# A change to a kernel

A Trainium2 kernel in raw Bass. Each change is traced through the code before it is run; then its result is given, and at the end why.

## The inputs

From the reference program:

~~~python
kernel_name = 'mk_conv_preact_d2_conv_nchw256_r4_c5e8cd'
~~~

The reference program's inputs, by name, type and shape:

~~~text
x: float32 [32, 64, 28, 28]
L0_conv_w1: float32 [256, 64, 3, 3]
L0_conv_bn1_scale: float32 [256]
L0_conv_bn1_bias: float32 [256]
L0_conv_bn1_mean: float32 [256]
L0_conv_bn1_var: float32 [256]
L0_conv_w2: float32 [256, 64, 3, 3]
L0_conv_bn2_scale: float32 [256]
L0_conv_bn2_bias: float32 [256]
L0_conv_bn2_mean: float32 [256]
L0_conv_bn2_var: float32 [256]
L0_conv_lambdas: float32 [4]
L1_conv_masks: float32 [8, 128, 128]
L1_conv_conv_w: float32 [1, 3, 7, 7]
L1_conv_in_gamma: float32 [64]
L1_conv_in_beta: float32 [64]
~~~

## The kernel

This version passes the check below. Parts that the changes do not touch are left out, as marked.

~~~python
from contextlib import ExitStack
import numpy as np
import concourse.bass as bass
from concourse import mybir
ALU = mybir.AluOpType
ACT = mybir.ActivationFunctionType
AX_X = mybir.AxisListType.X
F32 = mybir.dt.float32
BF16 = mybir.dt.bfloat16
F16 = mybir.dt.float16
P = 128
B, C, H, W = 32, 64, 28, 28
HW = H * W
HALF = HW // 2
RH = H // 2
TOP = RH + 1
NT = B // 2
G = 4
PW = W + 2
PAD = (H + 2) * PW
KS = 9
CH = 4
CP = CH * W
NJ = H // CH
MB, MH, MW = 8, 128, 128
KW = 7
NCH = 3
EPS = 1e-5
# ... lines 29 to 38 left out
K_RH = K_FIRST
K_ID = K_RH + H
# ... lines 41 to 43 left out
K_RW = K_SEL + 64
K_N = K_RW + CH * CP
Q_SCALE, Q_BIAS, Q_MEAN, Q_VAR, Q_LAM, Q_GAMMA, Q_BETA, Q_N = 0, 4, 8, 12, 16, 18, 19, 20
CLEARED = 5
BIG = 1024
LOW = 512 - HALF
AT_GROUP = 496
AT_ATT = 392
def wait(eng, sem, count):
    if count > 0:
        eng.wait_ge(sem, count)
def has(t):
    return 0 <= t < NT
def build(nc, x, w1, w2, par, scale1, masks, band_w, cst, out):
    x_v = x.rearrange("(t i) c h w -> t (i c) (h w)", i=2)
    out_v = out.rearrange("(t i) c h w -> t (i c) (h w)", i=2)
# ... lines 60 to 63 left out
    with ctx:
        def sb(name, shape, dt):
            return ctx.enter_context(nc.sbuf_tensor(name, shape, dt))
        def sem(name):
            return ctx.enter_context(nc.semaphore(name))
        X = sb("X", [P, NT, HW], F32)
# ... lines 70 to 72 left out
        round1 = sb("round1", [P, HW], F32)
        first = sb("first", [P, 2, HW], F16)
        round2 = sb("round2", [P, 2, HW], F16)
        gate0 = sb("gate0", [P, 2, HW], F16)
        S2 = sb("S2", [P, 2, 2, PAD], F16)
        RD = sb("RD", [P, 2, 2, 2, HW], F16)
        acc0 = sb("acc0", [P, 2, HW], F32)
        mask_b = sb("mask_b", [P, 2, HW], F32)
        att_b = sb("att_b", [P, 2, HW], F32)
# ... lines 82 to 87 stand in the diff
        veps = sb("veps", [P, 2, NT], F32)
        nm1 = sb("nm1", [P, NT], F32)
        ve1 = sb("ve1", [P, NT], F32)
        r1 = sb("r1", [P, NT], F32)
        nmr1 = sb("nmr1", [P, NT], F32)
        dm2 = sb("dm2", [P, NT], F32)
        b1 = sb("b1", [P, NT], F32)
        nm2 = sb("nm2", [P, NT], F32)
        ve2 = sb("ve2", [P, NT], F32)
        r2 = sb("r2", [P, NT], F32)
        nmr2 = sb("nmr2", [P, NT], F32)
        ve3 = sb("ve3", [P, NT], F32)
        r3 = sb("r3", [P, NT], F32)
        nsc3 = sb("nsc3", [P, NT], F32)
        sc3 = sb("sc3", [P, NT], F32)
        bi3 = sb("bi3", [P, NT], F32)
# ... lines 104 to 108 left out
        cs = sb("cs", [P, K_N], F32)
# ... lines 110 to 125 left out
        part = sb("part", [P, 3, 2], BF16)
# ... lines 127 to 129 left out
        g5 = sb("g5", [P, 2], F32)
        ng5 = sb("ng5", [P, 1], F32)
        mhalf = sb("mhalf", [P, 8], F32)
# ... lines 133 to 150 left out
        big = [ctx.enter_context(nc.psum_tensor(f"big{i}", [P, BIG], F32)) for i in range(3)]
        small = [ctx.enter_context(nc.psum_tensor(f"small{i}", [P, 512], F32)) for i in range(2)]
        SLOT = {"c2_0": 0, "c1_1": 0, "c1_0": 1, "y": 1, "c2_1": 2, "join": 2}
        def sums(name, first_half=0, halves=2):
            at = LOW + HALF * first_half
            return big[SLOT[name]][:, at:at + halves * HALF]
        def c1(t, q):
            return "c2_1" if t == 0 and q == 1 else f"c1_{q}"
        def inside(padded, row=0, rows=H):
            at = padded[:, PW + 1 + row * PW:PW + 1 + (row + rows - 1) * PW + W]
            return bass.AP(at.tensor, at.offset, [list(at.ap[0]), [PW, rows], [1, W]])
        def group1_at(n):
            a, z = BATCHES[n]
            at = AT_GROUP if n < 3 else AT_GROUP - 16
            return small[1 if n < 3 else 0][:, at:at + 2 * (z - a)]
        def group2_at():
            return small[0][:, AT_GROUP:AT_GROUP + 2]
        x_in = [sem(f"x_in{t}") for t in range(NT)]
        w1_in = [sem(f"w1_in{q}") for q in range(2)]
        w2_in, par_in, cst_in, mask_in, band_in = (
            sem(n) for n in ("w2_in", "par_in", "cst_in", "mask_in", "band_in"))
        cst_rest, row_in, half_ones = sem("cst_rest"), sem("row_in"), sem("half_ones")
        row_signed, row_spread, ones_ready = sem("row_signed"), sem("row_spread"), sem("ones_ready")
        top1, parted_top, gated_top = sem("top1"), sem("parted_top"), sem("gated_top")
        w1_signs, w1_ready, join_ready = sem("w1_signs"), sem("w1_ready"), sem("join_ready")
        scale_sign = sem("scale_sign")
        w2_signs, w2_sums, w2_flips, w2_ready, col_read = (
            sem(n) for n in ("w2_signs", "w2_sums", "w2_flips", "w2_ready", "col_read"))
        cleared, prep, prep_pow, bn1_ready = sem("cleared"), sem("prep"), sem("prep_pow"), sem("bn1_ready")
# ... lines 180 to 184 left out
        stats = [sem(f"stats{i}") for i in range(3)]
        local = [sem(f"local{i}") for i in range(3)]
        group1, group2 = sem("group1"), sem("group2")
        mean1, mean2 = sem("mean1"), sem("mean2")
        steps1, steps2 = sem("steps1"), sem("steps2")
        var1, var2 = sem("var1"), sem("var2")
        rstd1, rstd2, shift2 = sem("rstd1"), sem("rstd2"), sem("shift2")
        bias1, shift1, square1 = sem("bias1"), sem("shift1"), sem("square1")
# ... lines 193 to 195 left out
        conv2_done, rounded2, whole2, split = sem("conv2_done"), sem("rounded2"), sem("whole2"), sem("split")
        y_done, y_added, block_relu, x1_ready = (
            sem(n) for n in ("y_done", "y_added", "block_relu", "x1_ready"))
        mask_bc = [sem(f"mask_bc{i}") for i in range(2)]
        norm2, u_ready, turned, maxed, pooled, mask_col = (
            sem(n) for n in ("norm2", "u_ready", "turned", "maxed", "pooled", "mask_col"))
        att_done, sigm, att_stored = sem("att_done"), sem("sigm"), sem("att_stored")
        warm_ready, att_spread, picks_ready = sem("warm_ready"), sem("att_spread"), sem("picks_ready")
        att_bc = [sem(f"att_bc{i}") for i in range(2)]
        o_ready, o_last = sem("o_ready"), sem("o_last")
# ... lines 206 to 220 stand in the diff
            def load_x(t):
                if has(t):
                    sp.dma_start(X[:, t, :], x_v[t]).then_inc(x_in[t], 16)
            def load_mask(t):
                if not has(t):
                    return
                wait(sp, u_ready, t - 1)
                for i in range(2):
                    sp.dma_start(mask_b[64 * i:64 * i + 64, t % 2, :],
                                 m_dram[t * 2 + i].partition_broadcast(64)).then_inc(mask_bc[t % 2], 16)
            def store_attention(t):
                if has(t) and t % 2:
                    sp.wait_ge(sigm, t // 2 + 1)
                    sp.dma_start(a_group[t // 2], att_s[:, :]).then_inc(att_stored, 16)
            def load_attention(t):
                if not has(t):
                    return
                sp.wait_ge(att_stored, (t // 2 + 1) * 16)
                wait(sp, o_ready, t - 1)
                for i in range(2):
# ... lines 241 to 253 stand in the diff
                sp.dma_start(w1f[:, q, :], w1[q]).then_inc(w1_in[q], 16)
            sp.dma_start(w2f, w2).then_inc(w2_in, 16)
            load_x(1)
            sp.dma_start(cs[:, K_FIRST:K_N], cst[:, K_FIRST:K_N]).then_inc(cst_rest, 16)
            sp.dma_start(mfull, masks.rearrange("b h w -> h b w")).then_inc(mask_in, 16)
            load_x(2)
            load_x(3)
            sp.dma_start(band[:, :, :], band_w).then_inc(band_in, 16)
# ... lines 262 to 267 left out
            sp.wait_ge(mask_stored, 32)
# ... lines 269 to 273 left out
                    load_attention(k - 4)
                    load_attention(k - 3)
                store_out(k - 7)
# ... lines 277 to 285 stand in the diff
                flat = S2[:, :, :, :].rearrange("p a q n -> p (a q) n")
                inside = flat[:, :, 2 * PW - 1:2 * PW + 1]
                sides = bass.AP(inside.tensor, inside.offset, [list(inside.ap[0]), list(inside.ap[1]),
# ... lines 289 to 339 left out
            def power2(t):
                if not has(t):
                    return
                pool.wait_ge(var2, t + 1)
                pool.tensor_tensor(r2[:, t:t + 1], ve2[:, t:t + 1], mhalf[:, 0:1], ALU.pow).then_inc(rstd2, 1)
                pool.wait_ge(rstd2, t + 1)
                pool.tensor_tensor(nmr2[:, t:t + 1], nm2[:, t:t + 1], r2[:, t:t + 1], ALU.mult).then_inc(shift2, 1)
            def make_u(t):
                if has(t):
                    pool.wait_ge(norm2, t + 1)
                    pool.wait_ge(mask_bc[t % 2], (t // 2 + 1) * 32)
                    pool.tensor_tensor(o[:, t, :], o[:, t, :], mask_b[:, t % 2, :], ALU.mult).then_inc(u_ready, 1)
            def mask_column(t):
                if not has(t):
                    return
                if t == 0:
                    pool.wait_ge(mask_mix, 8)
                wait(pool, att_done, t // 2 - 1)
                pool.tensor_copy(red[:, t // 2 % 2, 2, 1:NJ + 1, 2 * (t % 2):2 * (t % 2) + 2].rearrange("p j b -> p b j"),
                                 mT[:, 2 * t:2 * t + 2, :]).then_inc(mask_col, 1)
            def attend(t):
                if has(t):
                    pool.wait_ge(u_ready, t + 1)
                    pool.wait_ge(att_bc[t % 2], (t // 2 + 1) * 32)
                    pool.tensor_tensor(o[:, t, :], o[:, t, :], att_b[:, t % 2, :], ALU.mult).then_inc(o_ready, 1)
            def add_x(t):
                if has(t):
                    pool.wait_ge(block_relu, t + 1)
                    pool.tensor_tensor(X[:, t, :], X[:, t, :], acc0[:, t % 2, :], ALU.add).then_inc(x1_ready, 1)
            def scale3(t):
                if not has(t):
                    return
                one = slice(t, t + 1)
                pool.wait_ge(local[2], t + 1)
                pool.tensor_scalar(ve3[:, one], mv[:, 2, t, 1:2], EPS, None, ALU.add).then_inc(var3, 1)
                pool.wait_ge(var3, t + 1)
                pool.tensor_tensor(r3[:, one], ve3[:, one], mhalf[:, 0:1], ALU.pow).then_inc(rstd3, 1)
                pool.wait_ge(rstd3, t + 1)
                pool.tensor_tensor(nsc3[:, one], r3[:, one], ng5[:, :], ALU.mult).then_inc(nscale3, 1)
                pool.wait_ge(nscale3, t + 1)
# ... lines 380 to 385 stand in the diff
                    pool.tensor_tensor(o[:, t, :], o[:, t, :], X[:, t, :], ALU.add).then_inc(fin_added, 1)
            pool.memset(mhalf[:, :], -0.5).then_inc(half_ready, 1)
            pool.memset(E[:, :, :], 0.0).then_inc(cleared, 1)
            pool.wait_ge(half_ready, 1)
            pool.wait_ge(prep, 1)
            pool.tensor_tensor(rs[:, :], pv[:, :], mhalf[:, 0:4], ALU.pow).then_inc(prep_pow, 1)
# ... lines 392 to 397 left out
            mix_weights()
            make_bias1(0)
            make_bias1(1)
# ... lines 401 to 407 stand in the diff
                last_sum(k - 7)
                power2(k - 1)
                mask_column(k - 1)
                if k in BATCH_STEP:
# ... lines 412 to 432 stand in the diff
                if not has(t):
                    return
                act.wait_ge(mean1, batch(t) + 1)
                wait(act, joined, t)
                act.activation(signs[:, :], X[:, t, :], ACT.Sign, bias=nm1[:, t:t + 1]).then_inc(signed, 1)
# ... lines 438 to 452 left out
            def round_sums1(t, q):
                act.wait_ge(conv1_done, t * 2 + q + 1)
                wait(act, whole1, t * 2 + q)
                act.activation(round1[:, :], sums(c1(t, q)), ACT.Copy, bias=ROUND, scale=1.0 / IMG)\
                   .then_inc(rounded1, 1)
                act.wait_ge(rounded1, t * 2 + q + 1)
                wait(act, parted1, t * 2 + q - 1)
                wait(act, gated0, t * 2 + q - 1)
                if t == 0:
                    act.activation(first[:, q, 0:TOP * W], round1[:, 0:TOP * W], ACT.Copy, bias=-ROUND)\
                       .then_inc(top1, 1)
                    act.activation(first[:, q, TOP * W:HW], round1[:, TOP * W:HW], ACT.Copy, bias=-ROUND)\
                       .then_inc(whole1, 1)
                    return
                act.activation(first[:, q, :], round1[:, :], ACT.Copy, bias=-ROUND).then_inc(whole1, 1)
            def round_sums2(t, hh):
                if not has(t):
                    return
                act.wait_ge(conv2_done, t * 2 + hh + 1)
                wait(act, whole2, t * 2 + hh - 1)
                wait(act, split, t * 2 + hh - 1)
                act.activation(round2[:, hh, :], sums(f"c2_{hh}"), ACT.Copy, bias=BASE - MID).then_inc(rounded2, 1)
            def move_back(t, hh):
                if not has(t):
                    return
                act.wait_ge(rounded2, t * 2 + hh + 1)
                wait(act, y_done, (t - 2) * 2 + hh + 1)
                act.activation(RD[:, t % 2, hh, 0, :], round2[:, hh, :], ACT.Copy, bias=-BASE).then_inc(whole2, 1)
            def relu_block(t):
                if has(t):
                    act.wait_ge(y_added, t + 1)
                    act.wait_ge(bias1, batch(t) + 1)
                    act.activation(acc0[:, t % 2, :], acc0[:, t % 2, :], ACT.Relu, bias=b1[:, t:t + 1])\
                       .then_inc(block_relu, 1)
            def normalise2(t):
                if has(t):
                    act.wait_ge(shift2, t + 1)
                    act.activation(o[:, t, :], X[:, t, :], ACT.Identity, bias=nmr2[:, t:t + 1],
                                   scale=r2[:, t:t + 1]).then_inc(norm2, 1)
            def sigmoid(t):
                if has(t) and t % 2:
                    act.wait_ge(att_done, t // 2 + 1)
                    wait(act, att_stored, t // 2 * 16)
                    act.activation(att_s[:, :], small[1][0:4 * NJ, AT_ATT:AT_ATT + CP], ACT.Sigmoid).then_inc(sigm, 1)
            def repeat_picks():
                act.wait_ge(cst_rest, 16)
                act.activation(picks[:, :, :], cs[0:4 * NJ, K_ID:K_ID + 4 * NJ].unsqueeze(2)
                               .to_broadcast([4 * NJ, 4 * NJ, 64]), ACT.Copy).then_inc(picks_ready, 1)
            def last_relu(t):
                if has(t):
# ... lines 503 to 508 stand in the diff
                   .then_inc(w1_signs, 1)
            act.dma_start(prm[:, :], par).then_inc(par_in, 16)
            act.dma_start(scale_row[:, :], scale1.unsqueeze(0)).then_inc(row_in, 16)
            act.wait_ge(half_ready, 1)
            act.activation(idle[:, :], mhalf[:, 0:4], ACT.Sign)
# ... lines 514 to 516 left out
            act.activation(scale_s[:, :], small[0][:, 0:2 * P], ACT.Copy).then_inc(scale_sign, 1)
# ... lines 518 to 522 left out
            act.activation(w2s[:, :, :].rearrange("p s o -> p (s o)"), w2f, ACT.Sign).then_inc(w2_signs, 1)
            for q in range(2):
# ... lines 525 to 562 stand in the diff
                    dve.wait_ge(x_in[t], 16)
                    stats_of(t, 0, X[:, t, :])
            def stats_x1(t):
                if has(t):
                    dve.wait_ge(x1_ready, t + 1)
# ... lines 568 to 578 stand in the diff
                dve.tensor_scalar(veps[:, n, a:z], ps[:, 1, :], EPS, None, ALU.add).then_inc(chain, 1)
                dve.tensor_tensor(dm[:, n, a:z], mv[:, n, a:z, 0], ps[:, 0, :], ALU.subtract).then_inc(chain, 1)
                dve.wait_ge(chain, 2 * count)
                if z - a == 1:
                    dve.scalar_tensor_tensor(ve[:, a:z], dm[:, n, a:z], dm[:, n, a:z], veps[:, n, a:z],
                                             ALU.mult, ALU.add).then_inc(var, 1)
                    return
                dve.tensor_tensor(dm2[:, a:z], dm[:, n, a:z], dm[:, n, a:z], ALU.mult).then_inc(square1, 1)
                dve.wait_ge(square1, count - 2)
                dve.tensor_tensor(ve[:, a:z], dm2[:, a:z], veps[:, n, a:z], ALU.add).then_inc(var, 1)
# ... lines 589 to 593 left out
            def terms2(t):
                if has(t):
                    dve.wait_ge(group2, t + 1)
                    group_terms(1, t, t + 1, group2_at(), nm2, ve2, mean2, steps2, t + 1, var2)
            def gates(t, q):
                row = TOP if t == 0 else 0
                at = row * W
# ... lines 601 to 603 left out
                ps = sums(c1(t, q))[:, at:HW]
# ... lines 605 to 611 left out
            def gates_top(q):
# ... lines 613 to 615 left out
                ps = sums(c1(0, q))[:, 0:n]
# ... lines 617 to 621 left out
            def split_sums(t, hh):
                if has(t):
                    dve.wait_ge(rounded2, t * 2 + hh + 1)
                    wait(dve, y_done, (t - 2) * 2 + hh + 1)
                    dve.scalar_tensor_tensor(RD[:, t % 2, hh, 1, :], round2[:, hh, :], BASE, sums(f"c2_{hh}"),
                                             ALU.subtract, ALU.subtract).then_inc(split, 1)
            def finish_block(t):
                if has(t):
                    dve.wait_ge(y_done, 2 * t + 2)
                    dve.wait_ge(rstd1, batch(t) + 1)
# ... lines 632 to 663 stand in the diff
                ins.then_inc(prep, 1)
                dve.wait_ge(prep, n_prep[0])
            def scales():
                dve.wait_ge(prep_pow, 1)
                link(dve.tensor_tensor(inv[:, :], prm[:, Q_SCALE:Q_SCALE + 4], rs[:, :], ALU.mult))
                link(dve.tensor_tensor(mshift[:, :], prm[:, Q_MEAN:Q_MEAN + 4], inv[:, :], ALU.mult))
# ... lines 670 to 756 left out
            flip_columns()
            keep_beta()
# ... lines 759 to 765 stand in the diff
                    stats_x(3)
                stats_x1(k - 1)
                if k == 1:
                    keep_mask_rows()
                reduce_chunks(k - 2, 0)
# ... lines 771 to 774 left out
                split_sums(k, 1)
# ... lines 776 to 780 left out
                terms2(k - 1)
# ... lines 782 to 787 left out
                    mix_masks()
                reduce_chunks(k - 2, 1)
# ... lines 790 to 813 stand in the diff
                a, z = BATCHES[n]
                pe.wait_ge(local[0], z)
                wait(pe, var1, n)
                if n >= 3:
                    k = next(k for k in BATCH_STEP if BATCH_STEP[k] == n)
                    wait(pe, pooled, 3 * (k - 1) - 4)
                    pe.wait_ge(var2, k - 1)
                pe.matmul(group1_at(n), cs[:, K_PAIR:K_PAIR + P],
                          mv[:, 0, a:z, :].rearrange("p t m -> p (t m)"), start=True, stop=True).then_inc(group1, 1)
            def group_2(t):
                if not has(t):
                    return
                pe.wait_ge(local[1], t + 1)
                wait(pe, pooled, 3 * t - 4)
                pe.matmul(group2_at(), cs[:, K_PAIR:K_PAIR + P], mv[:, 1, t, :], start=True, stop=True)\
                  .then_inc(group2, 1)
            def join(t):
# ... lines 831 to 838 left out
                for hh in range(2):
                    dst = small[hh][:, 0:HALF] if t == 1 else sums("join", hh, 1)
                    mm = pe.matmul(dst, join_w[:, :], signs[:, HALF * hh:HALF * (hh + 1)],
                                   start=True, stop=True)
                mm.then_inc(joined, 1)
            def window(row0, dy, dx, src):
                at = (row0 + dy) * PW + dx
                return bass.AP(src.tensor, src.offset + at, [list(src.ap[0]), [PW, RH], [1, W]])
            def conv1(t, q):
                pe.wait_ge(packed, t + 1)
                if q == 0:
                    wait(pe, y_added, t - 1)
                    wait(pe, gated, 2 * t - 1)
                else:
                    wait(pe, split, 2 * t - 1)
                acc = big[SLOT[c1(t, q)]]
                for s in range(KS):
                    for hh in range(2):
                        mm = pe.matmul(acc[:, LOW + HALF * hh:LOW + HALF * (hh + 1)],
                                       w1t[64 * hh:64 * hh + 64, q, s, :],
                                       window(RH * hh, s // 3, s % 3, E[64 * hh:64 * hh + 64, t % 2, :]),
                                       start=(s == 0), stop=(s == KS - 1))
                mm.then_inc(conv1_done, 1)
            def conv2(t, hh):
# ... lines 863 to 871 left out
                for s in range(9):
                    if t == 0 and hh == 0 and s == 5:
                        pe.wait_ge(w2_ready, 2)
                    for r in range(2):
                        for q in range(2):
                            mm = pe.matmul(acc[64 * q:64 * q + 64, LOW + HALF * r:LOW + HALF * (r + 1)],
# ... lines 878 to 881 left out
            def mix(t, hh):
                if not has(t):
                    return
                pe.wait_ge(split, 2 * t + hh + 1)
                if has(t + 1):
                    pe.wait_ge(gated, 2 * t + 3)
                pe.wait_ge(whole2, 2 * t + hh + 1)
                if t == 0 and hh == 0:
                    pe.wait_ge(mix_ready, 12)
                at = LOW + HALF * hh
                for m in range(6):
                    r, n = m // 3, m % 3
                    for i in range(2):
                        mm = pe.matmul(big[SLOT["y"]][64 * i:64 * i + 64, at:at + HALF], wa[:, i, r, n, :],
                                       RD[:, t % 2, hh, i, HALF * r:HALF * (r + 1)],
                                       start=(m == 0), stop=(m == 5))
                mm.then_inc(y_done, 1)
# ... lines 899 to 924 stand in the diff
                    pe.wait_ge(band_in, 16)
                for m in range(9):
                    c, dj = m // 3, m % 3
                    mm = pe.matmul(small[1][0:4 * NJ, AT_ATT:AT_ATT + CP],
                                   red[:, t // 2 % 2, c, dj:dj + NJ, :].rearrange("p j b -> p (j b)"),
                                   band[:, m * CH:(m + 1) * CH, :].rearrange("p k w -> p (k w)"),
                                   start=(m == 0), stop=(m == 8))
                mm.then_inc(att_done, 1)
            def keep_clock(n, bank):
# ... lines 934 to 951 stand in the diff
                for b in range(MB):
                    mm = pe.matmul(small[0][:, b * H:(b + 1) * H], mfull[:, b, :], cs[:, K_RH:K_RH + H],
                                   start=True, stop=True)
                mm.then_inc(mask_h, 1)
            def resize_mask_w():
                pe.wait_ge(mask_hs, 1)
                pe.wait_ge(cst_rest, 16)
                for k in range(CH):
                    mm = pe.matmul(small[0][0:CP, 0:MB * NJ], cs[:, K_RW + CP * k:K_RW + CP * (k + 1)],
                                   mh[:, :, k:H:CH], start=(k == 0), stop=(k == CH - 1))
                mm.then_inc(mask_hw, 1)
            def turn_mask():
                pe.wait_ge(mask_mix, 8)
                pe.wait_ge(mask_hs, 1)
                for g in range(2):
                    mm = pe.matmul(small[0][0:CP, CP * g:CP * (g + 1)],
# ... lines 968 to 970 left out
            def sum_weights(across):
                pe.wait_ge(w2_signs, 1)
                pe.wait_ge(half_ones, 4)
                for s in range(9):
                    if across:
                        mm = pe.matmul(big[0][:, 0:2], w2s[:, s, :], half_w[:, 0:P:64],
                                       start=(s == 0), stop=(s == 8))
                    else:
                        mm = pe.matmul(small[0][:, 0:P], half_w[:, :], w2s[:, s, :],
# ... lines 980 to 1000 left out
            keep_clock(6, big[0])
            pe.wait_ge(w1_ready, 1)
            conv1(0, 0)
            pe.wait_ge(w1_ready, 2)
            conv1(0, 1)
            group_1(1)
            sum_weights(False)
            sum_weights(True)
            fold_beta()
# ... lines 1010 to 1019 stand in the diff
                if k == 1:
                    turn_mask()
                turn(k - 2, 0)
                conv2(k, 1)
                if k == 1:
                    pe.wait_ge(mask_rows, 2)
# ... lines 1026 to 1033 stand in the diff
                for hh in range(2):
                    mix(k, hh)
# ... lines 1036 to 1054 stand in the diff
    inv = f(1.0) / f(n_out / n_in)
    kernel = max(inv, f(1.0))
    at = (np.arange(n_out, dtype=f) + f(0.5)) * inv - f(0.5)
    w = np.maximum(f(0), f(1) - np.abs(at[None, :] - np.arange(n_in, dtype=f)[:, None]) / kernel)
    return (w / w.sum(axis=0, keepdims=True)).astype(f)
def constants():
    cst = np.zeros((P, K_N), np.float32)
    cst[:, K_ID:K_ID + P] = np.eye(P)
# ... lines 1063 to 1083 left out
    for at, one, two in ((Q_SCALE, L0_conv_bn1_scale, L0_conv_bn2_scale), (Q_BIAS, L0_conv_bn1_bias, L0_conv_bn2_bias),
                         (Q_MEAN, L0_conv_bn1_mean, L0_conv_bn2_mean), (Q_VAR, L0_conv_bn1_var, L0_conv_bn2_var)):
# ... lines 1086 to 1113 left out
~~~

## The check

Each version is built for the chip and then run in the instruction-level simulator with its race detector on. The run must end, and the outputs must be finite and agree with the reference within bounds. A version can fail by a data race, a semaphore race, a deadlock, NaN or inf, wrong values, a read of memory that it has not written, or a refusal by the build. The simulator fills memory that was never written with NaN and refuses most reads of bytes that still belong to an earlier tile. The race detector takes semaphore waits and drains, with what follows from them, as order. Queue order serves between TensorE's matmuls and transposes, except in the row-tile case below; on another engine it does not order a compute instruction's write after an earlier compute instruction's read, whatever the distance. It also counts as data races, when nothing orders them, two engines on one PSUM bank and 32-partition quadrant, reads included; two matmuls from different row tiles of one tiling mode into one bank and quadrant; and two Pool instructions in which different Q7 cores both read or both write the same 16 partitions, the cores being counted from each operand's start partition. A wait on an engine's compute instruction covers its earlier compute instructions. Most reads of SBUF or PSUM bytes last written under another tensor's name are refused, padding included.

## Change 1, to the kernel above

~~~diff
--- before.py
+++ after.py
@@ -82,6 +82,10 @@
         picks = sb("picks", [4 * NJ, 4 * NJ, 64], F32)
         red = sb("red", [CP, 2, NCH, NJ + 2, 4], F32)
         att_s = sb("att_s", [4 * NJ, CP], F32)
+        turn_w = sb("turn_w", [P, P + 2], F32)
+        r2_sq = sb("r2_sq", [P, 1], F32)
+        r2_g5 = sb("r2_g5", [P, 1], F32)
+        r2_ng5 = sb("r2_ng5", [P, 1], F32)
         bnst = sb("bnst", [P, 3, NT, 2, 6], F32)
         mv = sb("mv", [P, 3, NT, 2], F32)
         dm = sb("dm", [P, 2, NT], F32)
@@ -206,15 +210,33 @@
         var3, rstd3, nscale3, scale3_ready = sem("var3"), sem("rstd3"), sem("nscale3"), sem("scale3_ready")
         fin_relu, fin_added, fin_last = sem("fin_relu"), sem("fin_added"), sem("fin_last")
         stored = sem("stored")
+        halves_added, halves_relu, halves_ready, u_parts = (
+            sem(n) for n in ("halves_added", "halves_relu", "halves_ready", "u_parts"))
+        turn_ready, last_scales, late_var, late_pow, o_halves, last_relus, last_sums = (
+            sem(n) for n in ("turn_ready", "last_scales", "late_var", "late_pow", "o_halves", "last_relus", "last_sums"))
+        scaled_late = {t: sem(f"scaled_late{t}") for t in range(9, NT)}
         BATCHES = [(0, 1), (1, 2), (2, 4), (4, 6), (6, 9), (9, 12), (12, 16)]
         BATCH_STEP = {2: 3, 4: 4, 7: 5, 10: 6}
         X_END = {1: (4, 5), 2: (6,), 3: (7, 8), 4: (10,), 5: (11,), 7: (13,), 9: (15,)}
         X_MID = {4: (9,), 6: (12,), 8: (14,)}
         def batch(t):
             return next(n for n, (a, z) in enumerate(BATCHES) if a <= t < z)
-        POOL_MASKS = NT - 1
-        POOL_ATTENDS = NT - 2
-        POOL_SUMS = NT - 3
+        LAST = NT - 1
+        LATE = NT - 7
+        STATS_ORDER = list(range(NT - 4)) + [15, 12, 14, 13]
+        LATE_POWS = [(9, 10), (10, 12), (15, 16), (12, 13), (14, 15), (13, 14)]
+        VECTOR_SUMS = [15, 12, 13]
+        def nth_stats(t):
+            return STATS_ORDER.index(t)
+        def nth_pow(t):
+            return next(n for n, (a, z) in enumerate(LATE_POWS) if a <= t < z)
+        LAST_BANKS = {14: (small[1], big[0][:, 512:BIG], small[0]),
+                      15: (big[2][:, 0:512], big[2][:, 512:BIG], big[0][:, 0:512])}
+        SPREAD = {14: big[0], 15: big[2]}
+        def turned_at(t, n):
+            return LAST_BANKS[t][n] if t in LAST_BANKS else small[1 - n % 2]
+        def half(m):
+            return slice(HALF * m, HALF * (m + 1))
         block = ctx.enter_context(nc.Block())
         @block.sync
         def _(sp):
@@ -241,13 +263,12 @@
                     sp.dma_start(att_b[64 * i:64 * i + 64, t % 2, :],
                                  a_dram[t * 2 + i].partition_broadcast(64)).then_inc(att_bc[t % 2], 16)
             def store_out(t):
-                if not has(t):
-                    return
-                if t < POOL_SUMS:
+                if has(t):
                     sp.wait_ge(fin_added, t + 1)
-                else:
-                    sp.wait_ge(fin_last, t - POOL_SUMS + 1)
-                sp.dma_start(out_v[t], o[:, t, :]).then_inc(stored, 16)
+                    sp.dma_start(out_v[t], o[:, t, :]).then_inc(stored, 16)
+            def store_last(n, t, part=slice(0, HW)):
+                sp.wait_ge(last_sums, n)
+                sp.dma_start(out_v[t][:, part], o[:, t, part]).then_inc(stored, 16)
             load_x(0)
             sp.dma_start(cs[:, 0:K_FIRST], cst[:, 0:K_FIRST]).then_inc(cst_in, 16)
             for q in range(2):
@@ -277,9 +298,15 @@
             store_attention(13)
             load_attention(12)
             load_attention(13)
-            for t in range(NT - 7, NT):
+            for t in (9, 10, 11):
                 store_out(t)
-            sp.wait_ge(stored, NT * 16)
+            store_last(1, 15, half(0))
+            store_last(2, 15, half(1))
+            store_last(3, 12)
+            sp.wait_ge(fin_added, 13)
+            sp.dma_start(out_v[14], o[:, 14, :]).then_inc(stored, 16)
+            store_last(4, 13)
+            sp.wait_ge(stored, (NT + 1) * 16)
         @block.gpsimd
         def _(pool):
             def clear_borders():
@@ -380,6 +407,20 @@
                 pool.tensor_scalar(bi3[:, one], mv[:, 2, t, 0:1], nsc3[:, one], g5[:, 1:2], ALU.mult, ALU.add)\
                     .then_inc(scale3_ready, 1)
                 pool.tensor_scalar(sc3[:, one], nsc3[:, one], -1.0, None, ALU.mult).then_inc(scale3_ready, 1)
+            def late_power(t):
+                n = nth_pow(t)
+                a, z = LATE_POWS[n]
+                pool.wait_ge(late_var, n + 1)
+                pool.tensor_tensor(r3[:, a:z], ve3[:, a:z], mhalf[:, 0:z - a], ALU.pow).then_inc(late_pow, 1)
+            def last_pair_scales():
+                pool.wait_ge(rstd2, NT)
+                one = r2[:, LAST:NT]
+                pool.tensor_tensor(r2_sq[:, :], one, one, ALU.mult).then_inc(last_scales, 1)
+                pool.tensor_tensor(r2_g5[:, :], one, g5[:, 0:1], ALU.mult).then_inc(last_scales, 1)
+                pool.tensor_tensor(r2_ng5[:, :], one, ng5[:, :], ALU.mult).then_inc(last_scales, 1)
+            def sum_14():
+                pool.wait_ge(last_relus, 4)
+                pool.tensor_tensor(o[:, 14, :], o[:, 14, :], X[:, 14, :], ALU.add).then_inc(fin_added, 1)
             def last_sum(t):
                 if has(t):
                     pool.wait_ge(fin_relu, t + 1)
@@ -401,7 +442,7 @@
             power1(2)
             make_bias1(2)
             pool.wait_ge(cleared, CLEARED)
-            for k in range(1, NT):
+            for k in range(1, NT - 1):
                 add_x(k - 1)
                 attend(k - 5)
                 scale3(k - 6)
@@ -412,21 +453,28 @@
                     power1(BATCH_STEP[k])
                     make_bias1(BATCH_STEP[k])
                 make_u(k - 1)
+            add_x(14)
+            attend(10)
+            last_sum(8)
+            power2(14)
+            late_power(9)
+            mask_column(14)
+            mask_column(15)
+            make_u(14)
             attend(11)
-            scale3(10)
+            power2(15)
+            last_pair_scales()
             last_sum(9)
-            power2(15)
-            mask_column(15)
             attend(12)
-            scale3(11)
+            late_power(10)
+            attend(13)
+            late_power(15)
             last_sum(10)
-            attend(13)
-            scale3(12)
+            late_power(12)
             last_sum(11)
-            scale3(13)
-            last_sum(12)
-            scale3(14)
-            scale3(15)
+            late_power(14)
+            late_power(13)
+            sum_14()
         @block.scalar
         def _(act):
             def sign_x(t):
@@ -503,6 +551,33 @@
                     act.wait_ge(scale3_ready, 2 * t + 2)
                     act.activation(o[:, t, :], o[:, t, :], ACT.Relu, bias=bi3[:, t:t + 1],
                                    scale=sc3[:, t:t + 1]).then_inc(fin_relu, 1)
+            def relu_halves(m):
+                act.wait_ge(halves_added, m + 1)
+                act.wait_ge(bias1, batch(LAST) + 1)
+                ps = sums("y", m, 1)
+                act.activation(ps, ps, ACT.Relu, bias=b1[:, LAST:NT]).then_inc(halves_relu, 1)
+            def make_turn_w():
+                act.wait_ge(rstd2, NT)
+                act.activation(turn_w[:, :], cs[:, K_ID:K_ID + P + 2], ACT.Copy, scale=r2[:, LAST:NT])\
+                   .then_inc(turn_ready, 1)
+            def scale_late(t):
+                one = slice(t, t + 1)
+                plus, minus = (r2_g5, r2_ng5) if t == LAST else (g5, ng5)
+                if t == LAST:
+                    act.wait_ge(last_scales, 3)
+                act.wait_ge(late_pow, nth_pow(t) + 1)
+                act.wait_ge(local[2], nth_stats(t) + 1)
+                act.activation(nsc3[:, one], r3[:, one], ACT.Copy, scale=minus[:, 0:1]).then_inc(scaled_late[t], 1)
+                act.activation(sc3[:, one], r3[:, one], ACT.Copy, scale=plus[:, 0:1]).then_inc(scaled_late[t], 1)
+                act.wait_ge(scaled_late[t], 1)
+                act.activation(bi3[:, one], mv[:, 2, t, 0:1], ACT.Identity, bias=g5[:, 1:2], scale=nsc3[:, one])\
+                   .then_inc(scaled_late[t], 1)
+                act.wait_ge(scaled_late[t], 3)
+            def late_relu(t, part=slice(0, HW), scale=True):
+                if scale:
+                    scale_late(t)
+                act.activation(o[:, t, part], o[:, t, part], ACT.Relu, bias=bi3[:, t:t + 1], scale=sc3[:, t:t + 1])\
+                   .then_inc(fin_relu if t < NT - 4 else last_relus, 1)
             def sign_w1(q):
                 act.wait_ge(w1_in[q], 16)
                 act.activation(w1s[:, q, :, :].rearrange("p s o -> p (s o)"), w1f[:, q, :], ACT.Sign)\
@@ -525,38 +600,48 @@
                 round_sums1(0, q)
             sign_x(1)
             pack_signs(1)
-            for k in range(NT):
+            for k in range(NT - 1):
                 round_sums2(k, 0)
                 move_back(k, 0)
-                if has(k + 1):
-                    round_sums1(k + 1, 0)
+                round_sums1(k + 1, 0)
                 last_relu(k - 7)
                 round_sums2(k, 1)
                 move_back(k, 1)
-                if has(k + 1):
-                    round_sums1(k + 1, 1)
+                round_sums1(k + 1, 1)
+                if k == 3:
+                    repeat_picks()
                 sigmoid(k - 3)
                 sign_x(k + 2)
                 normalise2(k - 1)
                 pack_signs(k + 2)
                 relu_block(k)
-            last_relu(9)
+            round_sums2(15, 0)
+            move_back(15, 0)
+            last_relu(8)
+            round_sums2(15, 1)
+            move_back(15, 1)
+            relu_halves(0)
+            normalise2(14)
+            relu_halves(1)
+            late_relu(9)
             sigmoid(13)
-            last_relu(10)
-            repeat_picks()
-            normalise2(15)
-            last_relu(11)
-            last_relu(12)
+            make_turn_w()
             sigmoid(15)
-            last_relu(13)
-            last_relu(14)
-            last_relu(15)
+            late_relu(10)
+            late_relu(11)
+            for m in range(2):
+                late_relu(15, half(m), m == 0)
+            late_relu(12)
+            late_relu(14)
+            late_relu(13)
         @block.vector
         def _(dve):
             def stats_of(t, n, src):
                 for i in range(2):
                     dve.bn_stats(bnst[:, n, t, i, :], src[:, HALF * i:HALF * (i + 1)]).then_inc(stats[n], 1)
-                dve.wait_ge(stats[n], 2 * t + 2)
+                add_up(t, n)
+            def add_up(t, n):
+                dve.wait_ge(stats[n], 2 * (nth_stats(t) if n == 2 else t) + 2)
                 dve.bn_aggr(mv[:, n, t, :], bnst[:, n, t, :, :]).then_inc(local[n], 1)
             def stats_x(t):
                 if has(t):
@@ -568,11 +653,18 @@
                     stats_of(t, 1, X[:, t, :])
             def stats_o(t):
                 if has(t):
-                    if t < POOL_ATTENDS:
-                        dve.wait_ge(o_ready, t + 1)
-                    else:
-                        dve.wait_ge(o_last, t - POOL_ATTENDS + 1)
+                    dve.wait_ge(o_ready, t + 1)
                     stats_of(t, 2, o[:, t, :])
+            def late_eps(t):
+                a, z = LATE_POWS[nth_pow(t)]
+                if t < z - 1:
+                    return
+                dve.wait_ge(local[2], nth_stats(t) + 1)
+                if t == LAST:
+                    dve.wait_ge(last_scales, 1)
+                    dve.tensor_scalar(ve3[:, a:z], mv[:, 2, t, 1:2], r2_sq[:, :], EPS, ALU.mult, ALU.add).then_inc(late_var, 1)
+                else:
+                    dve.tensor_scalar(ve3[:, a:z], mv[:, 2, a:z, 1], EPS, None, ALU.add).then_inc(late_var, 1)
             def group_terms(n, a, z, sums_at, nm, ve, mean, chain, count, var):
                 ps = sums_at.rearrange("p (t m) -> p m t", m=2)
                 dve.tensor_scalar(nm[:, a:z], ps[:, 0, :], -1.0, None, ALU.mult).then_inc(mean, 1)
@@ -632,32 +724,48 @@
                     wait(dve, x1_ready, t - 1)
                     dve.scalar_tensor_tensor(acc0[:, t % 2, :], X[:, t, :], r1[:, t:t + 1], sums("y"),
                                              ALU.mult, ALU.add).then_inc(y_added, 1)
-            def add_x(t):
-                dve.wait_ge(block_relu, t + 1)
-                dve.wait_ge(x1_ready, t)
-                dve.tensor_tensor(X[:, t, :], X[:, t, :], acc0[:, t % 2, :], ALU.add).then_inc(x1_ready, 1)
-            def make_u(t):
-                dve.wait_ge(norm2, t + 1)
-                dve.wait_ge(mask_bc[t % 2], (t // 2 + 1) * 32)
-                dve.wait_ge(u_ready, t)
-                dve.tensor_tensor(o[:, t, :], o[:, t, :], mask_b[:, t % 2, :], ALU.mult).then_inc(u_ready, 1)
+            def finish_half(m):
+                ps = sums("y", m, 1)
+                dve.wait_ge(y_done, 2 * LAST + m + 1)
+                dve.wait_ge(rstd1, batch(LAST) + 1)
+                dve.scalar_tensor_tensor(ps, X[:, LAST, half(m)], r1[:, LAST:NT], ps, ALU.mult, ALU.add)\
+                   .then_inc(halves_added, 1)
+            def add_half(m):
+                ps = sums("y", m, 1)
+                dve.wait_ge(halves_relu, m + 1)
+                dve.tensor_tensor(ps, ps, X[:, LAST, half(m)], ALU.add).then_inc(halves_ready, 1)
+                dve.wait_ge(halves_ready, m + 1)
+                dve.bn_stats(bnst[:, 1, LAST, m, :], ps).then_inc(stats[1], 1)
+            def make_u_part(n):
+                a, z = ((0, 3 * CP), (3 * CP, HW))[n]
+                dve.wait_ge(mean2, NT)
+                dve.wait_ge(mask_bc[LAST % 2], (LAST // 2 + 1) * 32)
+                dve.scalar_tensor_tensor(o[:, LAST, a:z], sums("y")[:, a:z], nm2[:, LAST:NT], mask_b[:, LAST % 2, a:z],
+                                         ALU.add, ALU.mult).then_inc(u_parts, 1)
             def reduce_chunks(t, n):
                 if not has(t):
                     return
                 dve.wait_ge(turned, t * 3 + n + 1)
                 wait(dve, att_done, t // 2 - 1)
                 j0, nj = 3 * n, min(3, NJ - 3 * n)
-                ps = small[1 - n % 2][0:CP, 0:nj * (P + 2)].rearrange("p (j m) -> p j m", m=P + 2)
+                ps = turned_at(t, n)[0:CP, 0:nj * (P + 2)].rearrange("p (j m) -> p j m", m=P + 2)
                 dst = [red[:, t // 2 % 2, c, 1 + j0:1 + j0 + nj, 2 * (t % 2):2 * (t % 2) + 2] for c in range(2)]
                 dve.tensor_reduce(dst[1], ps[:, :, 0:P].rearrange("p j (i c) -> p j i c", i=2), AX_X, ALU.max)\
                    .then_inc(maxed, 1)
                 dve.tensor_copy(dst[0], ps[:, :, P:P + 2]).then_inc(pooled, 1)
             def attend_last(t):
-                dve.wait_ge(att_spread, t - POOL_ATTENDS + 1)
-                dve.tensor_tensor(o[:, t, :], o[:, t, :], big[t % 2][:, LOW:LOW + HW], ALU.mult).then_inc(o_last, 1)
-            def last_sum(t):
-                dve.wait_ge(fin_relu, t + 1)
-                dve.tensor_tensor(o[:, t, :], o[:, t, :], X[:, t, :], ALU.add).then_inc(fin_last, 1)
+                n = {15: 0, 14: 1}[t]
+                for m in range(2):
+                    ps = SPREAD[t][:, LOW + HALF * m:LOW + HALF * (m + 1)]
+                    dve.wait_ge(att_spread, 2 * n + m + 1)
+                    dve.tensor_tensor(o[:, t, half(m)], o[:, t, half(m)], ps, ALU.mult).then_inc(o_halves, 1)
+                    dve.wait_ge(o_halves, 2 * n + m + 1)
+                    dve.bn_stats(bnst[:, 2, t, m, :], o[:, t, half(m)]).then_inc(stats[2], 1)
+                add_up(t, 2)
+            def late_sum(t, part=slice(0, HW), n=0):
+                dve.wait_ge(last_relus, n)
+                src = sums("y")[:, part] if t == LAST else X[:, t, part]
+                dve.tensor_tensor(o[:, t, part], o[:, t, part], src, ALU.add).then_inc(last_sums, 1)
             n_prep = [0]
             def link(ins):
                 n_prep[0] += 1
@@ -759,7 +867,7 @@
             for q in range(2):
                 gates(0, q)
             stats_x(2)
-            for k in range(NT):
+            for k in range(NT - 1):
                 stats_o(k - 6)
                 split_sums(k, 0)
                 if k == 0:
@@ -790,24 +898,41 @@
                 reduce_chunks(k - 2, 2)
                 for t in X_END.get(k, ()):
                     stats_x(t)
+            stats_o(9)
+            late_eps(9)
+            split_sums(15, 0)
+            stats_x1(14)
+            reduce_chunks(13, 0)
+            split_sums(15, 1)
+            terms2(14)
+            finish_half(0)
+            reduce_chunks(13, 1)
+            reduce_chunks(13, 2)
+            finish_half(1)
+            for m in range(2):
+                add_half(m)
+            add_up(LAST, 1)
             stats_o(10)
-            add_x(15)
-            stats_x1(15)
-            reduce_chunks(14, 0)
             terms2(15)
+            for n in range(2):
+                make_u_part(n)
+            for t in (14, 15):
+                for n in range(3):
+                    reduce_chunks(t, n)
             stats_o(11)
-            reduce_chunks(14, 1)
-            reduce_chunks(14, 2)
-            make_u(15)
+            late_eps(11)
+            attend_last(15)
+            late_eps(15)
             stats_o(12)
-            for n in range(3):
-                reduce_chunks(15, n)
+            late_eps(12)
+            attend_last(14)
+            late_eps(14)
+            late_sum(15, half(0), 1)
+            late_sum(15, half(1), 2)
             stats_o(13)
-            for t in range(POOL_ATTENDS, NT):
-                attend_last(t)
-                stats_o(t)
-            for t in range(POOL_SUMS, NT):
-                last_sum(t)
+            late_eps(13)
+            late_sum(12, n=3)
+            late_sum(13, n=5)
         @block.tensor
         def _(pe):
             def group_1(n):
@@ -899,26 +1024,38 @@
             def turn(t, n):
                 if not has(t):
                     return
-                if n == 0:
+                if t == LAST:
+                    pe.wait_ge(u_parts, min(n, 1) + 1)
+                    if n == 0:
+                        pe.wait_ge(turn_ready, 1)
+                        pe.wait_ge(split, 2 * NT)
+                    elif n == 2:
+                        wait(pe, sigm, 7)
+                elif t == LAST - 1:
+                    if n == 0:
+                        pe.wait_ge(u_ready, t + 1)
+                        pe.wait_ge(pooled, t * 3)
+                    elif n == 2:
+                        pe.wait_ge(var2, NT)
+                elif n == 0:
                     pe.wait_ge(u_ready, t + 1)
                     wait(pe, var1, 3)
                     wait(pe, pooled, t * 3)
-                    if t == NT - 2:
-                        pe.wait_ge(sigm, t // 2)
                 elif n == 1:
-                    wait(pe, var2, t + 1 if t == 14 else min(t + 2, NT))
+                    wait(pe, var2, t + 2)
                 else:
                     pe.wait_ge(pooled, t * 3 + 1)
                     wait(pe, sigm, t // 2)
                 for j in range(3 * n, min(3 * n + 3, NJ)):
                     at = (j - 3 * n) * (P + 2)
-                    mm = pe.matmul(small[1 - n % 2][0:CP, at:at + P + 2], o[:, t, CP * j:CP * (j + 1)],
-                                   cs[:, K_ID:K_ID + P + 2], start=True, stop=True)
+                    mm = pe.matmul(turned_at(t, n)[0:CP, at:at + P + 2], o[:, t, CP * j:CP * (j + 1)],
+                                   turn_w[:, :] if t == LAST else cs[:, K_ID:K_ID + P + 2], start=True, stop=True)
                 mm.then_inc(turned, 1)
             def attention(t):
                 if not has(t) or t % 2 == 0:
                     return
                 pe.wait_ge(pooled, t * 3 + (4 if t < NT - 3 else 3))
+                wait(pe, sigm, t // 2)
                 pe.wait_ge(var1, 3)
                 pe.wait_ge(mask_col, t + 1)
                 if t == 1:
@@ -934,18 +1071,17 @@
                 for _ in range(n):
                     pe.matmul(bank[:, LOW:512], warm[:, 0:P], warm[:, :], start=True, stop=True)
             def spread_attention(t):
-                if t == POOL_ATTENDS:
+                if t == LAST:
                     pe.wait_ge(picks_ready, 1)
                     pe.wait_ge(sigm, NT // 2)
-                    pe.wait_ge(y_added, NT)
-                for at in range(0, HW, CP):
-                    row = at // CP * 4 + 2 * (t % 2)
-                    for a, b in ((at, min(at + CP, HALF)), (max(at, HALF), at + CP)):
-                        if a < b:
-                            mm = pe.matmul(big[t % 2][:, LOW + a:LOW + b],
-                                           picks[:, row:row + 2, :].rearrange("p r c -> p (r c)"),
-                                           att_s[:, a - at:b - at], start=True, stop=True)
-                mm.then_inc(att_spread, 1)
+                for m in range(2):
+                    lo, hi = HALF * m, HALF * (m + 1)
+                    for j in range(lo // CP, (hi - 1) // CP + 1):
+                        row = 4 * j + 2 * (t % 2)
+                        a, b = max(lo, CP * j), min(hi, CP * (j + 1))
+                        mm = pe.matmul(SPREAD[t][:, LOW + a:LOW + b], picks[:, row:row + 2, :].rearrange("p r c -> p (r c)"),
+                                       att_s[:, a - CP * j:b - CP * j], start=True, stop=True)
+                    mm.then_inc(att_spread, 1)
             def resize_mask():
                 pe.wait_ge(mask_in, 16)
                 pe.wait_ge(packed, 2)
@@ -1010,10 +1146,9 @@
             keep_clock(6, big[0][:, 512:BIG])
             join(1)
             keep_clock(3, big[0][:, 512:BIG])
-            for k in range(NT):
+            for k in range(NT - 1):
                 conv2(k, 0)
-                if has(k + 1):
-                    conv1(k + 1, 0)
+                conv1(k + 1, 0)
                 if k == 0:
                     resize_mask()
                     group_1(2)
@@ -1026,8 +1161,7 @@
                 if k in BATCH_STEP:
                     group_1(BATCH_STEP[k])
                 group_2(k - 1)
-                if has(k + 1):
-                    conv1(k + 1, 1)
+                conv1(k + 1, 1)
                 if k == 0:
                     resize_mask_w()
                 attention(k - 3)
@@ -1036,19 +1170,24 @@
                 turn(k - 2, 1)
                 turn(k - 2, 2)
                 join(k + 2)
+            conv2(15, 0)
+            turn(13, 0)
+            conv2(15, 1)
+            mix(15, 0)
+            group_2(14)
+            turn(13, 1)
+            turn(13, 2)
+            mix(15, 1)
+            keep_clock(3, big[0][:, 0:512])
             attention(13)
+            keep_clock(4, big[0][:, 0:512])
+            group_2(15)
             for n in range(3):
                 turn(14, n)
-            pe.wait_ge(split, 2 * NT)
-            keep_clock(8, big[2])
-            group_2(15)
-            keep_clock(10, big[2])
             for n in range(3):
                 turn(15, n)
-            keep_clock(3, big[2])
             attention(15)
-            keep_clock(2, big[2])
-            for t in range(POOL_ATTENDS, NT):
+            for t in (15, 14):
                 spread_attention(t)
 def resize_weights(n_in, n_out):
     f = np.float32
~~~

### Trace

1. Hunks in order.
 - Tensors: turn_w, r2_sq, r2_g5, r2_ng5, about 532 bytes a partition.
 - Semaphores and tables: new tail semaphores, STATS_ORDER, LATE_POWS, LAST_BANKS, SPREAD, turned_at, half.
 - SP: stores of 9 to 15, with tile 15 in two halves; the final `stored` count.
 - Pool: loop ends at k=14; late_power, last_pair_scales, sum_14; new tail order.
 - ACT: relu_halves, make_turn_w, scale_late, late_relu; repeat_picks moves to k==3; new tail.
 - DVE: finish_half, add_half, make_u_part, late_eps, late_sum, attend_last by halves; reduce_chunks reads turned_at.
 - PE: turn's waits and banks, attention's extra sigm wait, spread_attention by halves, new tail.

2. PSUM map. LOW = 512-392 = 120. Each `big` is two banks and each `small` is one. sums("y") is big[1] columns 120 to 904, with half 0 in the first bank and half 1 in the second. conv2(15,0) uses big[0], conv2(15,1) uses big[2].

3. Can DVE and ACT work on "y" while mix(15,1) runs? finish_half(0) waits `y_done` >= 31 and touches only big[1]'s first bank, while mix(15,1) writes the second. relu_halves(m) waits `halves_added` m+1; add_half(m) waits `halves_relu` m+1. Each half passes PE, DVE, ACT, DVE in order. make_u_part waits `mean2` >= 16, later than both add_half calls. The DVE ops have one PSUM tensor input each (`ps` with X, or sums("y") with mask_b). The Trainium skill's PSUM page limits VectorE to one PSUM tensor input, so these are legal.

4. Late statistics. DVE runs 11, attend_last(15), 12, attend_last(14), 13; STATS_ORDER puts 15, 12, 14, 13 at indices 12 to 15. Tile 15 makes `stats[2]` 26, and add_up waits 2*12+2 = 26. late_eps fires for 9, 11, 15, 12, 14, 13, each time at the last tile of an entry in LATE_POWS; `late_var` counts 1 to 6 in the same order as Pool's late_power calls. Counts agree.

5. Last relus. ACT increments last_relus for 15 half 0, 15 half 1, 12, 14, 13: 1 to 5. DVE waits 1, 2, 3, 5; Pool's sum_14 waits 4. fin_added reaches 12 through last_sum(11), then 13 by sum_14; SP waits 13 for tile 14. Stores number 14 whole and two halves plus the third of the late sums: tiles 0 to 14 give 15, tile 15 gives 2, so 17 = NT+1. This closes.

6. Deadlock in the tail? Pool's last_sum(10) needs late_relu(10) on ACT, behind sigmoid(15). That needs attention(15): pooled >= 48 and mask_col >= 16. mask_column(15) is early on Pool, and reduce_chunks(15,·) comes before stats_o(11) on DVE. late_relu(10) needs late_power(10), placed before last_sum(10) and fed by late_eps(11), which needs attend(11), earlier still. No cycle is seen.

7. Banks of turn(14,·): `14: (small[1], big[0][:, 512:BIG], small[0])`.
 - n=2, small[0]: group_2(15) writes columns 496 to 498 there and DVE reads them in terms2(15). turn waits `var2` >= 16, which follows that read.
 - n=1, big[0]'s second bank: last readers are split_sums(15,0) and round_sums2(15,0). mix(15,0) earlier on PE waits `split` >= 31 and `whole2` >= 31. Closed.
 - n=0, small[1]: waits are `pe.wait_ge(u_ready, t + 1)`, 15, and `pe.wait_ge(pooled, t * 3)`, 42. The second covers DVE's reduce_chunks(13,0) and (13,2). Is there any other reader of small[1]?

8. There is: sigmoid(13) on ACT reads `small[1][0:4 * NJ, AT_ATT:AT_ATT + CP]`, partitions 0 to 27, columns 392 to 504. attention(13) on PE writes those columns, then PE runs keep_clock(4), group_2(15), turn(14,0). turn(14,0) writes small[1] partitions 0 to 111, columns 0 to 389. The columns are disjoint, but bank and quadrant 0 are the same. The old branch had `if t == NT - 2: pe.wait_ge(sigm, t // 2)`, i.e. sigm >= 7; the diff removes it.

9. Does another chain imply sigm >= 7 before turn(14,0)?
 - attention(13) waits only sigm >= 6.
 - group_2(15) waits `local[1]` >= 16, from add_up(LAST,1), which depends on halves_relu 2. ACT issues relu_halves(1) before late_relu(9) and sigmoid(13), so that covers nothing later.
 - u_ready 15 comes from make_u(14): norm2 >= 15 (normalise2(14), before sigmoid(13) on ACT) and mask_bc[0]. On Pool it precedes attend(11); attend(10) and mask_column(15) reach only back to attention(11).
 - load_mask's calls are in left-out lines. Its own wait is u_ready, and the printed store_attention(13), the SP step that waits sigm 7, stands after the main loop, directly followed by load_attention(12).
 - pooled 42 comes from DVE, whose reduce_chunks(13,·) wait att_done >= 5; stats_o(9) waits o_ready 10.
 - Later waits come too late: turn(15,0) on turn_ready (after sigmoid(13) on ACT), turn(15,2) on `sigm` 7.
 No edge is found. The sigm 7 wait sits at turn(15,2), which writes big[0]'s first bank, not small[1].

10. Remaining banks. turn(15,0) and (15,1) use big[2], freed by split 32 and whole2 32; turn(15,2) uses big[0]'s first bank, only keep_clock's after conv2. attention(15) writes small[1] after pooled 48 and sigm 7. spread_attention(15) writes big[2] after sigm 8, which follows pooled 48; spread(14) writes big[0], its readers equally done. These close.

11. Weighing. Counts, operands and the other banks hold. The one fault is PE's turn(14,0) write against ACT's sigmoid(13) read in small[1], quadrant 0, with nothing ordering them. The Trainium skill's PSUM page says two engines on one bank and quadrant collide even at disjoint columns, and the check counts this as a data race. Values would likely stay right, so the detector's report should come first.

Verdict before the run: it fails with a data race (chance of passing: 6 in 100).

### Result

The version failed with a data race.

~~~text
PsumBankConflict: PSUM bank conflict (core 0): PE WRITE(small1) and the earlier Activation READ(small1) both use PSUM bank 7, partitions 0-31, and nothing orders them: the earlier instruction is Activation instruction #224 and engine PE is only synchronized with Activation instructions through #219.
Prior Instruction I-1340 : ACT Activation wait:S[att_stored]>=96 out=[dt.float32@att_s_set:[[112, 28], [1, 112]]] in=[dt.float32@small1_set+392:[[512, 28], [1, 112]], 0, 1, 0] func=ActivationFunctionType.Sigmoid  update:S[sigm]++1
Current Instruction I-5281 :  PE Matmult wait:S[pooled]>=42 out=[dt.float32@small1_set:[[512, 112], [1, 130]]] in=[dt.float32@cs_set+284:[[1054, 128], [1, 130]], dt.float32@o_set+10976:[[12544, 128], [1, 112]]] start_tensor_calc=True stop_tensor_calc=True tile_size=(128, 128) tile_position=(0, 0) 
~~~

## Trying a fix

Steps 8 and 9 found it: sigmoid(13), Activation #224, reads small1 while PE's turn(14,0) writes it after waiting `u_ready` >= 15 and `pooled` >= 42; PE is synchronized through #219. A repair can supply `sigm` >= 7 before that first write; the wait in turn(15,2) comes later.

~~~diff
--- before.py
+++ after.py
@@ -1034,4 +1034,5 @@
                 elif t == LAST - 1:
                     if n == 0:
+                        pe.wait_ge(sigm, t // 2)
                         pe.wait_ge(u_ready, t + 1)
                         pe.wait_ge(pooled, t * 3)
~~~

With t = 14 the wait asks for `sigm` 7, the increment of sigmoid(13), so its read precedes all of turn(14,0). The new risk is a cycle. sigmoid(13) needs attention(13), relu_halves and late_relu(9), whose PE inputs all precede turn(14,0); its `att_stored` 96 comes from tile 11's store. The increment to 8 needs attention(15), after this wait. No space is added. A fault hidden in the rest of the tail is the main doubt. Chance of passing: 86 in 100.

The patched version passed the check.

The pass confirms that the restored wait orders the read of `sigmoid(13)` before `turn(14,0)` and closes no cycle; the patched version was not run on a chip. The patch cures the fault and keeps the new tail. It gives up the overlap of `turn(14,0)` with that sigmoid. The same wait could also stand in the PE tail after `group_2(15)`, just before the loop over `turn(14, n)`.

## Why change 1 failed

The rule is in the check and on the Trainium skill's PSUM page: a TensorE write and a ScalarE read in one bank and quadrant collide even at disjoint columns, and a chip is exposed to the same hazard (not run). Before the change, `if t == NT - 2: pe.wait_ge(sigm, t // 2)` held that turn until the sigmoid had read its bank.

The trace in hindsight. Steps 8 and 9 decided it: the removed `sigm` wait, the shared bank and quadrant, and the finding that `group_2(15)` reaches ACT only as far as `relu_halves(1)`. Step 5's "Stores number 14 whole" leaves aside tile 12's store, which it adds as "the third of the late sums": tiles 0 to 14 give 15 whole stores, and its total of 17 is right. Step 9's remark on `load_mask` rested on calls in left-out lines; the message settles that they supply no order. The later banks of step 10 and the counts of steps 4 to 6 also stand in the patched version, which passed.

To carry over. When a change drops a semaphore wait before a matmul into a shared PSUM bank, list every access of another engine, read or write, to that bank in the same quadrant, at other columns too, and show what still orders each one against the matmul.
